# Separate low-part semaphores for the two splits of the normalised activations, and an earlier batch hand-over across PE, ScalarE and VectorE

A Trainium2 kernel in raw Bass, reviewed for correctness before it was run.

## The reference

~~~python
import numpy as np
import jax
import jax.numpy as jnp
def _softmax(x, axis=-1):
    return jax.nn.softmax(x, axis=axis)
def _gelu(x):
    return jax.nn.gelu(x, approximate=True)
def _silu(x):
    return jax.nn.silu(x)
def _sigmoid(x):
    return jax.nn.sigmoid(x)
def _layernorm(x, axis=-1, eps=1e-05):
    m = jnp.mean(x, axis=axis, keepdims=True)
    v = jnp.var(x, axis=axis, keepdims=True)
    return (x - m) / jnp.sqrt(v + eps)
def _scatter_add(tgt, idx, src, axis=0):
    return tgt.at[idx].add(src)
def _segment_sum(src, seg, n):
    return jax.ops.segment_sum(src, seg, n)
kernel_name = 'mk_recurrent_d1_jaxref_r8_6585af'
def setup_inputs(seed: int=0):
    np.random.seed(seed)
    _w = jnp.asarray
    def _L0_attn_setup():
        import jax, jax.numpy as jnp
        import numpy as np
        B, N, D_MODEL, H, D_HEAD = (1, 256, 128, 16, 64)
        A0, A1, LIM = (1.0, 1.0, 1.0)
        def _fastmax_causal_p1(q, k, v):
            qn = jnp.max(jnp.linalg.norm(q, axis=-1), axis=-1)[..., None, None]
            kn = jnp.max(jnp.linalg.norm(k, axis=-1), axis=-1)[..., None, None]
            q = LIM * q / qn
            k = LIM * k / kn
            n = q.shape[2]
            kv = jnp.cumsum(k[..., :, None] * v[..., None, :], axis=2)
            num = A0 * jnp.cumsum(v, axis=2) + A1 * jnp.einsum('bhnd,bhnde->bhne', q, kv)
            ksum = jnp.cumsum(k, axis=2)
            den = A0 * jnp.arange(1, n + 1, dtype=q.dtype) + A1 * jnp.einsum('bhnd,bhnd->bhn', q, ksum)
            return num / den[..., None]
        key = jax.random.key(seed)
        ks = jax.random.split(key, 6)
        s = 1.0 / np.sqrt(D_MODEL).astype(np.float32)
        return {'X': jax.random.normal(ks[0], (B, N, D_MODEL), jnp.float32), 'Wq': jax.random.normal(ks[1], (H * D_HEAD, D_MODEL), jnp.float32) * s, 'Wk': jax.random.normal(ks[2], (H * D_HEAD, D_MODEL), jnp.float32) * s, 'Wv': jax.random.normal(ks[3], (H * D_HEAD, D_MODEL), jnp.float32) * s, 'Wo': jax.random.normal(ks[4], (D_MODEL, H * D_HEAD), jnp.float32) * s, 'bo': jnp.zeros((D_MODEL,), jnp.float32)}
    _L0_attn_in = _L0_attn_setup()
    def _L0_ffn_setup():
        import jax, jax.numpy as jnp
        import numpy as np
        DIM = 128
        HIDDEN = 384
        SCALE = 1.0 / 127.0
        def _dequant(w_int, dtype):
            return w_int.astype(dtype) * jnp.asarray(SCALE, dtype)
        key = jax.random.key(seed)
        k_x, k_g, k_u, k_d = jax.random.split(key, 4)
        x = jax.random.normal(k_x, (4, 256, DIM), dtype=jnp.float32)
        w_gate = jax.random.randint(k_g, (HIDDEN, DIM), -127, 128, dtype=jnp.int32)
        w_up = jax.random.randint(k_u, (HIDDEN, DIM), -127, 128, dtype=jnp.int32)
        w_down = jax.random.randint(k_d, (DIM, HIDDEN), -127, 128, dtype=jnp.int32)
        return {'x': x, 'w_gate': w_gate, 'w_up': w_up, 'w_down': w_down}
    _L0_ffn_in = _L0_ffn_setup()
    _d = {'L0_attn_X': _L0_attn_in['X'], 'L0_attn_Wq': _L0_attn_in['Wq'], 'L0_attn_Wk': _L0_attn_in['Wk'], 'L0_attn_Wv': _L0_attn_in['Wv'], 'L0_attn_Wo': _L0_attn_in['Wo'], 'L0_attn_bo': _L0_attn_in['bo'], 'L0_ffn_w_gate': _L0_ffn_in['w_gate'], 'L0_ffn_w_up': _L0_ffn_in['w_up'], 'L0_ffn_w_down': _L0_ffn_in['w_down']}
    _x0 = _d['L0_attn_X']
    _d['L0_attn_X'] = jax.random.normal(jax.random.fold_in(jax.random.key(seed), 1), (16, 512, 128), dtype=_x0.dtype)
    del _x0
    return _d
def reference(L0_attn_X, L0_attn_Wq, L0_attn_Wk, L0_attn_Wv, L0_attn_Wo, L0_attn_bo, L0_ffn_w_gate, L0_ffn_w_up, L0_ffn_w_down):
    def _L0_attn_ref(X, Wq, Wk, Wv, Wo, bo):
        import jax, jax.numpy as jnp
        import numpy as np
        B, N, D_MODEL, H, D_HEAD = (1, 256, 128, 16, 64)
        A0, A1, LIM = (1.0, 1.0, 1.0)
        def _fastmax_causal_p1(q, k, v):
            qn = jnp.max(jnp.linalg.norm(q, axis=-1), axis=-1)[..., None, None]
            kn = jnp.max(jnp.linalg.norm(k, axis=-1), axis=-1)[..., None, None]
            q = LIM * q / qn
            k = LIM * k / kn
            n = q.shape[2]
            kv = jnp.cumsum(k[..., :, None] * v[..., None, :], axis=2)
            num = A0 * jnp.cumsum(v, axis=2) + A1 * jnp.einsum('bhnd,bhnde->bhne', q, kv)
            ksum = jnp.cumsum(k, axis=2)
            den = A0 * jnp.arange(1, n + 1, dtype=q.dtype) + A1 * jnp.einsum('bhnd,bhnd->bhn', q, ksum)
            return num / den[..., None]
        b, n, _ = X.shape
        def heads(W):
            return (X @ W.T).reshape(b, n, H, D_HEAD).transpose(0, 2, 1, 3)
        q, k, v = (heads(Wq), heads(Wk), heads(Wv))
        vh = _fastmax_causal_p1(q, k, v)
        vh = vh.transpose(0, 2, 1, 3).reshape(b, n, H * D_HEAD)
        return vh @ Wo.T + bo
    def _L0_ffn_ref(x, w_gate, w_up, w_down):
        import jax, jax.numpy as jnp
        import numpy as np
        DIM = 128
        HIDDEN = 384
        SCALE = 1.0 / 127.0
        def _dequant(w_int, dtype):
            return w_int.astype(dtype) * jnp.asarray(SCALE, dtype)
        wg = _dequant(w_gate, x.dtype)
        wu = _dequant(w_up, x.dtype)
        wd = _dequant(w_down, x.dtype)
        gate = jnp.einsum('bsd,hd->bsh', x, wg)
        up = jnp.einsum('bsd,hd->bsh', x, wu)
        h = jax.nn.silu(gate) * up
        return jnp.einsum('bsh,dh->bsd', h, wd)
    x = L0_attn_X
    xn = _layernorm(x, axis=-1)
    s = _L0_attn_ref(xn, L0_attn_Wq, L0_attn_Wk, L0_attn_Wv, L0_attn_Wo, L0_attn_bo)
    g = _silu(_L0_ffn_ref(xn, L0_ffn_w_gate, L0_ffn_w_up, L0_ffn_w_down))
    x = x + s * g
    return x
_drawn_inputs = setup_inputs
def setup_inputs(seed=0):
    import zlib
    import numpy as np
    out = dict(_drawn_inputs(seed))
    spreads = {'L0_attn_bo': (0.0, 0.1)}
    factors = {}
    for name, (base, spread) in spreads.items():
        noise = np.random.default_rng([zlib.crc32(name.encode()), seed]).standard_normal(out[name].shape)
        drawn = base * np.exp(spread * noise) if base else spread * noise
        out[name] = jnp.asarray(drawn.astype(out[name].dtype))
    for name, factor in factors.items():
        out[name] = (out[name] * factor).astype(out[name].dtype)
    return out
~~~

## The kernel before

This version passed the check below.

Parts that the change does not touch are left out, as marked.

~~~python
from contextlib import ExitStack
import concourse.bass as bass
from concourse import mybir
ALU = mybir.AluOpType
ACT = mybir.ActivationFunctionType
AX = mybir.AxisListType
F32 = mybir.dt.float32
F32R = mybir.dt.float32r
F16 = mybir.dt.float16
I32 = mybir.dt.int32
P = 128
DH = 64
VE = DH + 1
LN_EPS = 1e-5
DEQUANT = 1.0 / 127.0
X_SCALE = 64.0
V_LOG = 9
V_SCALE = 2.0 ** V_LOG
W_SCALE = 256.0
def build(nc, X, WqT, WkT, WvT, WoT, bo, WgT, WuT, WdT, out):
    NB, N, D = X.shape
    HD = WqT.shape[1]
    FF = WgT.shape[1]
    C = N // P
    NP = HD // P
    NF = FF // P
    assert D == P and N == C * P and C == 4 and NP == 8 and NF == 3
    x_dram = X.rearrange("b (c p) d -> b p c d", p=P)
    out_dram = out.rearrange("b (c p) d -> b p c d", p=P)
    with ExitStack() as ctx:
        def sb(name, shape, dt=F32):
            return ctx.enter_context(nc.sbuf_tensor(name, shape, dt))
        def pb(name):
            return ctx.enter_context(nc.psum_tensor(name, [P, 512], F32))
        def sem(name):
            return ctx.enter_context(nc.semaphore(name))
# ... lines 37 to 86 left out
        xn = sb("xn", [P, C, D])
        xr_hi = sb("xr_hi", [P, N], F32R)
        xr_lo = sb("xr_lo", [P, N], F32R)
        xh_hi = sb("xh_hi", [P, N], F16)
        xh_lo = sb("xh_lo", [P, N], F16)
# ... lines 92 to 126 left out
        b_oT = pb("b_oT")
        b_x = pb("b_x")
        b_y = pb("b_y")
        def o_bank(i):
# ... lines 131 to 141 left out
        row_sq_ps = sem("row_sq_ps")
        wv_sq_ready = sem("wv_sq_ready")
        ones_r_ready = sem("ones_r_ready")
        diag_ready = sem("diag_ready")
        down_ps = sem("down_ps")
        wv_scaled = sem("wv_scaled")
        ffn_scaled = sem("ffn_scaled")
        wo_scaled = sem("wo_scaled")
        wq_hi_ready = sem("wq_hi_ready")
        wq_lo_ready = sem("wq_lo_ready")
        wk_hi_ready = sem("wk_hi_ready")
        wk_lo_ready = sem("wk_lo_ready")
        wv_hi_ready = sem("wv_hi_ready")
        wv_lo_ready = sem("wv_lo_ready")
        ffn_hi_ready = sem("ffn_hi_ready")
        ffn_lo_ready = sem("ffn_lo_ready")
        wo_hi_ready = sem("wo_hi_ready")
        wo_lo_ready = sem("wo_lo_ready")
        v_pad_ready = sem("v_pad_ready")
        fill_ready = sem("fill_ready")
        pool_const = sem("pool_const")
        zero_fill = sem("zero_fill")
        stats_done = sem("stats_done")
        moment_step = sem("moment_step")
        mean_ready = sem("mean_ready")
        var_ready = sem("var_ready")
        rstd_ready = sem("rstd_ready")
        xn_ready = sem("xn_ready")
        xnT_ps = sem("xnT_ps")
        xr_hi_ready = sem("xr_hi_ready")
        xh_hi_ready = sem("xh_hi_ready")
        x_lo_ready = sem("x_lo_ready")
        x_res_ready = sem("x_res_ready")
        q_ps = sem("q_ps")
        q_ready = sem("q_ready")
        q_sq_ready = sem("q_sq_ready")
        k_ps = sem("k_ps")
        k_ready = sem("k_ready")
        k_sq_ready = sem("k_sq_ready")
        v_ps = sem("v_ps")
        v_hi_ready = sem("v_hi_ready")
        v_lo_ready = sem("v_lo_ready")
        v1_ready = sem("v1_ready")
        v_sum_a = sem("v_sum_a")
        v_sum_ready = sem("v_sum_ready")
        sum_hi_ready = sem("sum_hi_ready")
        sum_lo_ready = sem("sum_lo_ready")
        norms_ps = sem("norms_ps")
        norm_max_ready = sem("norm_max_ready")
        norm_cols_ready = sem("norm_cols_ready")
        nb_ready = sem("nb_ready")
        norm_sq_ready = sem("norm_sq_ready")
        norm_inv_ready = sem("norm_inv_ready")
        q_norm_ready = sem("q_norm_ready")
        k_tok_ps = sem("k_tok_ps")
        k_tok_ready = sem("k_tok_ready")
        state_ps = sem("state_ps")
        state_part = sem("state_part")
        scores_ps = sem("scores_ps")
        weights_ready = sem("weights_ready")
        w16_hi0_ready = sem("w16_hi0_ready")
        w16_hi1_ready = sem("w16_hi1_ready")
        w16_lo0_ready = sem("w16_lo0_ready")
# ... lines 205 to 224 left out
        def some(count):
            return not isinstance(count, int) or count > 0
        def batches(eng, body):
            body(0, True, False)
# ... lines 229 to 233 left out
        def _(sp):
# ... lines 235 to 247 left out
            sp.dma_start(bo_col[:, :], bo.rearrange("(p o) -> p o", o=1)).then_inc(wo_in, 16)
            def body(b, first, last):
                if not first:
                    store(b - 1)
                if not last:
                    sp.wait_ge(x_res_ready, b + 1)
                    sp.wait_ge(xn_ready, b + 1)
# ... lines 255 to 259 left out
        def _(pool):
# ... lines 261 to 294 left out
            def value_sums_lo(n):
                pool.wait_ge(sum_hi_ready, n + 1)
                if some(n):
                    pool.wait_ge(o_ps, 2 * n)
                pool.tensor_tensor(sum_lo[:, :, :, :], v_sum[:, :, :, :], sum_hi[:, :, :, :], ALU.subtract)\
                    .then_inc(sum_lo_ready, 1)
            def weights_lo0(u):
                pool.wait_ge(w16_hi0_ready, u + 1)
                if some(2 * u):
                    pool.wait_ge(o_ps, 2 * u)
                pool.tensor_tensor(w_lo[:, 0], weights[:, 0], w_hi[:, 0], ALU.subtract).then_inc(w16_lo0_ready, 1)
            def invert_norms(n):
                pool.wait_ge(norm_sq_ready, n + 1)
                if some(n):
                    pool.wait_ge(q_norm_ready, n)
                pool.tensor_tensor(norm_inv[:, :], norm_sq[:, :], minus_half[:, 0:2], ALU.pow)\
                    .then_inc(norm_inv_ready, 1)
            def values_lo(n, par):
                pool.wait_ge(v_hi_ready, n + 1)
                pool.wait_ge(v1_ready, n + 1)
                if some(2 * n - 2):
                    pool.wait_ge(o_ps, 2 * n - 2)
                pool.tensor_tensor(v_lo[:, par, :, :, 0:DH].rearrange("p c h e -> p (c h) e"),
                                   v1[:, :, :, 0:DH].rearrange("p c h e -> p (c h) e"),
                                   v_hi[:, par, :, :, 0:DH].rearrange("p c h e -> p (c h) e"),
                                   ALU.subtract).then_inc(v_lo_ready, 1)
            pool.wait_ge(pool_const, 16)
            pool.wait_ge(fill_ready, 2)
# ... lines 323 to 328 left out
            for i, (lo, w, hi) in enumerate((
                    (wg_p[1][:, :], wg[:, :], wg_p[0][:, :]), (wu_p[1][:, :], wu[:, :], wu_p[0][:, :]),
                    (wd_p[1][:, :, :], wd[:, :, :], wd_p[0][:, :, :]))):
                pool.wait_ge(ffn_hi_ready, i + 1)
                pool.tensor_tensor(lo, w, hi.bitcast(F32), ALU.subtract).then_inc(ffn_lo_ready, 1)
            pool.wait_ge(pool_const, 18)
            pool.wait_ge(v_pad_ready, 3)
# ... lines 336 to 338 left out
            value_sums_lo(0)
            def body(b, first, last):
                for t in range(NP):
                    u = b * NP + t
                    weights_lo0(u)
                    if t == 5 and not last:
                        ln_rstd_of(b + 1)
                    if not (last and t == NP - 1):
                        value_sums(u + 1)
                        invert_norms(u + 1)
# ... lines 349 to 352 left out
        def _(pe):
# ... lines 354 to 358 left out
            def tile(parts, t):
                return [w[:, t * P:(t + 1) * P] for w in parts]
            xr = (xr_hi[:, :], xr_lo[:, :])
            def qk_weights(half):
                pe.wait_ge(wq_hi_ready, half)
# ... lines 364 to 414 left out
            def scores(u):
# ... lines 416 to 419 left out
                for h in range(2):
# ... lines 421 to 424 left out
                    mm.then_inc(scores_ps, 1)
            def attend_sums(u, par):
                pe.wait_ge(weights_ready, 2 * u + 2)
                pe.wait_ge(v_hi_ready, u + 1)
                pe.wait_ge(v_lo_ready, u + 1)
                pe.wait_ge(sum_lo_ready, u + 1)
                pe.matmul(o_bank(0)[:, 1], w_ones[:, :], v_hi[:, par, 0], start=True, stop=False,
                          skip_group_check=True)
                pe.matmul(o_bank(0)[:, 1], w_ones[:, :], v_lo[:, par, 0], start=False, stop=False,
                          skip_group_check=True)
                pe.matmul(o_bank(1), w_ones[:, :], sum_hi[:, :, :, :], start=True, stop=False,
# ... lines 436 to 438 left out
            def attend_states(u):
                pe.wait_ge(state_part, 6 * (u + 1))
                for c in range(1, C):
                    pe.matmul(o_bank(c // 2)[:, c % 2], q_norm[:, c * P:(c + 1) * P], state[:, c - 1],
                              start=False, stop=False, skip_group_check=True)
            def attend_own(u, par):
                pe.wait_ge(w16_lo0_ready, u + 1)
                pe.wait_ge(w16_lo1_ready, u + 1)
                for i in range(2):
                    for c in range(2 * i, 2 * i + 2):
                        for h in range(2):
                            mm = split_product(o_bank(i)[:, c % 2, h], (w_hi[:, h, c], w_lo[:, h, c]),
                                               (v_hi[:, par, c, h, :], v_lo[:, par, c, h, :]), start=False)
                    mm.then_inc(o_ps, 1)
            def turn_outputs(u):
                pe.wait_ge(o_ready, 2 * (u + 1))
                if some(u):
                    pe.wait_ge(oT_lo_ready, u)
                for c in range(C):
                    mm = pe.transpose(b_oT[:, c * P:(c + 1) * P], o[:, c].rearrange("p h e -> p (h e)"), ident[:, :])
                mm.then_inc(oT_ps, 1)
            def project_out(u, t, mixed_before):
                pe.wait_ge(oT_hi_ready, u + 1)
                pe.wait_ge(oT_lo_ready, u + 1)
                if t == 0:
                    if some(mixed_before):
                        pe.wait_ge(mixed_ready, mixed_before)
                split_product(b_y[:, :], [w[:, t, :] for w in wo_p], (oT_hi[:, :], oT_lo[:, :]),
                              start=(t == 0), stop=(t == NP - 1)).then_inc(y_part, 1)
            def ffn_gate(b, f):
                if f == 0:
                    if some(b):
                        pe.wait_ge(gate_ready, b)
                else:
                    pe.wait_ge(hidden_ready, b * NF + f)
                split_product(b_x[:, :], tile(wg_p, f), xr).then_inc(gate_h_ps, 1)
            def ffn_up(b, f):
                pe.wait_ge(silu_h_ready, b * NF + f + 1)
                if f == 0 and some(b):
                    pe.wait_ge(out_ready, b)
                split_product(b_x[:, :], tile(wu_p, f), xr).then_inc(up_ps, 1)
            def ffn_down(b, last):
                if not last:
                    pe.wait_ge(xh_hi_ready, b + 2)
                    pe.wait_ge(x_lo_ready, 2 * b + 4)
                for f in range(NF):
                    pe.wait_ge(hid_hi_ready, b * NF + f + 1)
                    pe.wait_ge(hid_lo_ready, b * NF + f + 1)
                    mm = split_product(b_x[:, :], [w[:, f, :] for w in wd_p], (hid_hi[:, f, :], hid_lo[:, f, :]),
                                       start=(f == 0), stop=(f == NF - 1))
                mm.then_inc(ffn_ps, 1)
            def turn_xn(b):
                pe.wait_ge(xn_ready, b + 1)
                if some(b * NF):
                    pe.wait_ge(hidden_ready, b * NF)
                for c in range(C):
                    mm = pe.transpose(b_x[:, c * P:(c + 1) * P], xn[:, c, :], ident[:, :])
                mm.then_inc(xnT_ps, 1)
            def turn_mixed(b, silu_count):
                pe.wait_ge(mixed_ready, b + 1)
                pe.wait_ge(silu_h_ready, silu_count)
                for c in range(C):
                    mm = pe.transpose(b_x[:, c * P:(c + 1) * P], mixed[:, c * P:(c + 1) * P], ident[:, :])
                mm.then_inc(final_ps, 1)
            pe.wait_ge(pool_const, 16)
            pe.wait_ge(fill_ready, 2)
            pe.wait_ge(wv_sq_ready, 1)
            for t in range(NP):
                mm = pe.matmul(b_y[:, t:t + 1], wv_sq[:, t * P:(t + 1) * P], ones[:, 0:1], start=True, stop=True)
            mm.then_inc(row_sq_ps, 1)
            turn_xn(0)
            pe.wait_ge(ones_r_ready, 1)
            for i in range(2):
                pe.wait_ge(diag_ready, i + 1)
                pe.matmul(b_s[i][:, :], ones_r[:, :], down_diag[:, 4 * i:4 * i + 4, :], start=True, stop=True)\
                    .then_inc(down_ps, 1)
            pe.wait_ge(xh_hi_ready, 1)
            pe.wait_ge(x_lo_ready, 2)
            qk_weights(1)
            project_qk(0, 0)
            v_weights(1)
            project_v(0, 0)
            pe.wait_ge(pool_const, 18)
            norms(0)
            keys_by_token(0)
            spread_norms(0)
            states(0)
            def body(b, first, last):
                for t in range(NP):
                    u = b * NP + t
                    par = t % 2
                    nt = (t + 1) % NP
                    more = not (last and t == NP - 1)
                    scores(u)
                    if more:
                        if t == NP - 1:
                            pe.wait_ge(xh_hi_ready, b + 2)
                            pe.wait_ge(x_lo_ready, 2 * b + 4)
                        if first and t == 3:
                            qk_weights(2)
                        project_qk(u + 1, nt)
                        if first and t == 3:
                            v_weights(2)
                        project_v(u + 1, nt)
                    if not (first and t == 0):
                        turn_outputs(u - 1)
                    if t == 1 and not first:
                        turn_mixed(b - 1, b * NF + 1)
                    attend_sums(u, par)
                    if more:
                        norms(u + 1)
                    attend_states(u)
                    if more:
                        keys_by_token(u + 1)
                        spread_norms(u + 1)
                    attend_own(u, par)
                    if t == 6 and not last:
                        turn_xn(b + 1)
                    if first and t == 1:
                        pe.wait_ge(wo_hi_ready, 1)
                        pe.wait_ge(wo_lo_ready, 1)
                    if not (first and t == 0):
                        project_out(u - 1, (t - 1) % NP, b)
                    if more:
                        states(u + 1)
                    if first and t in (0, 1, 7):
                        ffn_weights(min(t, 2) + 1)
                    if t in (0, 2, 4):
                        ffn_gate(b, t // 2)
                    if t in (1, 3, 5):
                        ffn_up(b, t // 2)
                    if t == 7:
                        ffn_down(b, last)
            batches(pe, body)
            turn_outputs(NB * NP - 1)
            project_out(NB * NP - 1, NP - 1, NB - 1)
            pe.wait_ge(gate_ready, NB)
            turn_mixed(NB - 1, NB * NF)
        @block.scalar
        def _(act):
            def split_hi(out, value, ready, scale=1.0):
                act.activation(out, value, ACT.Copy, scale=scale).then_inc(ready, 1)
            def copy_qk(n):
                act.wait_ge(q_ps, n + 1)
                if some(n):
                    act.wait_ge(scores_ps, 2 * n)
                act.activation(qT[:, :], b_q[:, :], ACT.Copy).then_inc(q_ready, 1)
                act.wait_ge(k_ps, n + 1)
                if some(n):
                    act.wait_ge(norms_ps, n)
                act.activation(kT[:, :], b_k[:, :], ACT.Copy).then_inc(k_ready, 1)
                act.activation(q_sq[:, :], b_q[:, :], ACT.Square).then_inc(q_sq_ready, 1)
            def copy_v(n, par):
                act.wait_ge(v_ps, n + 1)
                act.activation(v_hi[:, par, :, :, 0:DH].rearrange("p c h e -> p (c h) e"),
                               b_v[:, :].rearrange("p (c e) -> p c e", e=DH), ACT.Copy, scale=1.0 / X_SCALE)\
                    .then_inc(v_hi_ready, 1)
# ... lines 596 to 616 left out
            def copy_oT(u):
# ... lines 618 to 620 left out
                act.activation(oT_hi[:, :], b_oT[:, :], ACT.Copy).then_inc(oT_hi_ready, 1)
            def copy_xnT(b):
                act.wait_ge(xnT_ps, b + 1)
                if some(b * NP):
                    act.wait_ge(v_ps, b * NP)
                if some(b * NF):
                    act.wait_ge(up_ps, b * NF)
                act.activation(xr_hi[:, :], b_x[:, :], ACT.Copy).then_inc(xr_hi_ready, 1)
                act.activation(xh_hi[:, :], b_x[:, :], ACT.Copy, scale=X_SCALE).then_inc(xh_hi_ready, 1)
            def silu_hidden(b, f):
                act.wait_ge(gate_h_ps, b * NF + f + 1)
                if some(b * NF + f):
                    act.wait_ge(hidden_ready, b * NF + f)
                act.activation(silu_gate[:, :], b_x[:, :], ACT.Silu).then_inc(silu_h_ready, 1)
            def hidden_hi(b, f):
                act.wait_ge(hidden_ready, b * NF + f + 1)
# ... lines 637 to 643 left out
            act.wait_ge(wk_in, 16)
            act.activation(wk_p[0][:, halves[0]], wk[:, halves[0]], ACT.Copy).then_inc(wk_hi_ready, 1)
            copy_xnT(0)
            act.activation(wq_p[0][:, halves[1]], wq[:, halves[1]], ACT.Copy).then_inc(wq_hi_ready, 1)
            act.activation(wk_p[0][:, halves[1]], wk[:, halves[1]], ACT.Copy).then_inc(wk_hi_ready, 1)
            for i in range(2):
                act.wait_ge(wv_scaled, i + 1)
                act.activation(wv_p[0][:, halves[i]], wv_s[:, halves[i]], ACT.Copy).then_inc(wv_hi_ready, 1)
            for i, (part, w) in enumerate(((wg_p[0][:, :], wg[:, :]), (wu_p[0][:, :], wu[:, :]),
                                           (wd_p[0][:, :, :], wd[:, :, :]))):
                act.wait_ge(ffn_scaled, i + 1)
                act.activation(part, w, ACT.Copy).then_inc(ffn_hi_ready, 1)
            act.wait_ge(v_pad_ready, 3)
            copy_qk(0)
            copy_v(0, 0)
            copy_k_tok(0)
            value_sums_hi(0)
            act.wait_ge(wo_scaled, 1)
            act.activation(wo_p[0][:, :, :], wo_s[:, :, :], ACT.Copy).then_inc(wo_hi_ready, 1)
            def body(b, first, last):
                for t in range(NP):
                    u = b * NP + t
                    more = not (last and t == NP - 1)
                    weights_hi0(u)
                    if more:
                        copy_qk(u + 1)
                    if not (first and t == 0):
                        copy_oT(u - 1)
                    if more:
                        copy_v(u + 1, (t + 1) % 2)
                        copy_k_tok(u + 1)
                    if t in (2, 4, 6):
                        hidden_hi(b, t // 2 - 1)
                    if more:
                        value_sums_hi(u + 1)
                    if t == 6 and not last:
                        copy_xnT(b + 1)
                    if t in (0, 2, 4):
                        silu_hidden(b, t // 2)
                    if t == 7:
                        act.wait_ge(ffn_ps, b + 1)
                        if some(b):
                            act.wait_ge(mixed_ready, b)
                        act.activation(gate[:, :], b_x[:, :], ACT.Silu).then_inc(gate_ready, 1)
            batches(act, body)
            copy_oT(NB * NP - 1)
        @block.vector
        def _(dve):
            def ln_statistics(b):
                dve.wait_ge(x_loaded, 16 * (b + 1))
                for c in range(C):
                    dve.bn_stats(ln_stats[:, c, :], x_in[:, c, :]).then_inc(stats_done, 1)
            def ln_moments(b):
                dve.wait_ge(stats_done, (b + 1) * C)
                dve.tensor_tensor(ln_gap[:, :], ln_stats[:, :, 1], ln_stats[:, :, 4], ALU.subtract)\
                    .then_inc(moment_step, 1)
                dve.tensor_tensor(ln_sum[:, :], ln_stats[:, :, 1], ln_stats[:, :, 4], ALU.add)\
                    .then_inc(moment_step, 1)
                dve.tensor_tensor(ln_dev[:, :], ln_stats[:, :, 2], ln_stats[:, :, 5], ALU.add)\
                    .then_inc(moment_step, 1)
                dve.wait_ge(moment_step, 5 * b + 3)
                dve.scalar_tensor_tensor(out=ln_gap2[:, :], in0=ln_gap[:, :], scalar=0.25, in1=ln_gap[:, :],
                                         op0=ALU.mult, op1=ALU.mult).then_inc(moment_step, 1)
                dve.tensor_scalar(ln_dev2[:, :], ln_dev[:, :], 1.0 / D, LN_EPS, ALU.mult, ALU.add)\
                    .then_inc(moment_step, 1)
                dve.tensor_scalar(ln_mean[:, :], ln_sum[:, :], 0.5, None, ALU.mult).then_inc(mean_ready, 1)
                dve.wait_ge(moment_step, 5 * b + 5)
                dve.tensor_tensor(ln_var[:, :], ln_dev2[:, :], ln_gap2[:, :], ALU.add).then_inc(var_ready, 1)
            def ln_apply(b):
                dve.wait_ge(rstd_ready, b + 1)
                dve.wait_ge(mean_ready, b + 1)
                if some(b):
                    dve.wait_ge(xnT_ps, b)
                for c in range(C):
                    last = dve.tensor_scalar(xn[:, c, :], x_in[:, c, :], ln_mean[:, c:c + 1], ln_rstd[:, c:c + 1],
                                             ALU.subtract, ALU.mult)
                last.then_inc(xn_ready, 1)
            def split_xn(b):
                dve.wait_ge(xr_hi_ready, b + 1)
                dve.wait_ge(xh_hi_ready, b + 1)
                dve.tensor_tensor(xr_lo[:, :], b_x[:, :], xr_hi[:, :].bitcast(F32), ALU.subtract)\
                    .then_inc(x_lo_ready, 1)
                dve.scalar_tensor_tensor(out=xh_lo[:, :], in0=b_x[:, :], scalar=X_SCALE, in1=xh_hi[:, :],
                                         op0=ALU.mult, op1=ALU.subtract).then_inc(x_lo_ready, 1)
            def normalise_q(n):
                dve.wait_ge(norm_inv_ready, n + 1)
                dve.wait_ge(q_ready, n + 1)
                if some(2 * n):
                    dve.wait_ge(o_ps, 2 * n)
                dve.tensor_scalar(q_norm[:, :], qT[:, :], norm_inv[:, 0:1], norm_inv[:, 1:2], ALU.mult, ALU.mult)\
                    .then_inc(q_norm_ready, 1)
            def make_weights(u, h):
                dve.wait_ge(scores_ps, 2 * u + h + 1)
                if h == 0 and some(u):
                    dve.wait_ge(w16_lo0_ready, u)
                dve.scalar_tensor_tensor(out=weights[:, h], in0=b_s[h][:, :].rearrange("p (c q) -> p c q", c=C),
                                         scalar=W_SCALE, in1=causal_all, op0=ALU.add, op1=ALU.mult)\
                    .then_inc(weights_ready, 1)
            causal_all = causal[:, :].rearrange("p (o q) -> p o q", o=1).to_broadcast([P, C, P])
            def split_weights1(u):
                dve.wait_ge(weights_ready, 2 * u + 2)
                if some(2 * u):
                    dve.wait_ge(o_ps, 2 * u)
                dve.tensor_copy(w_hi[:, 1], weights[:, 1]).then_inc(w16_hi1_ready, 1)
                dve.wait_ge(w16_hi1_ready, u + 1)
                dve.tensor_tensor(w_lo[:, 1], weights[:, 1], w_hi[:, 1], ALU.subtract).then_inc(w16_lo1_ready, 1)
            def outputs_lo(u):
                dve.wait_ge(oT_hi_ready, u + 1)
                dve.tensor_tensor(oT_lo[:, :], b_oT[:, :], oT_hi[:, :].bitcast(F32), ALU.subtract)\
                    .then_inc(oT_lo_ready, 1)
            def hidden_lo(b, f):
                dve.wait_ge(hid_hi_ready, b * NF + f + 1)
                dve.tensor_tensor(hid_lo[:, f, :], hidden[:, :], hid_hi[:, f, :].bitcast(F32), ALU.subtract)\
                    .then_inc(hid_lo_ready, 1)
            def normalise(u):
                for i in range(2):
                    dve.wait_ge(o_ps, 2 * u + i + 1)
# ... lines 761 to 763 left out
                for i in range(2):
                    dve.wait_ge(rden_ready, 2 * u + i + 1)
                    dve.tensor_tensor(o[:, 2 * i:2 * i + 2], o_bank(i)[:, :, :, 0:DH],
                                      rden[:, 2 * i:2 * i + 2].to_broadcast([P, 2, 2, DH]), ALU.mult)\
                        .then_inc(o_ready, 1)
            def reduce_norms(n):
# ... lines 770 to 772 left out
                if some(n):
                    dve.wait_ge(nb_ready, n)
                dve.tensor_scalar(norm_cols[:, :], norm_pick[:, :], norm_max[:, :], None, ALU.mult)\
                    .then_inc(norm_cols_ready, 1)
            def sum_states(n, c):
# ... lines 778 to 794 left out
            def mix(b):
# ... lines 796 to 799 left out
                dve.scalar_tensor_tensor(out=mixed[:, :], in0=b_y[:, :], scalar=bo_col[:, :], in1=gate[:, :],
                                         op0=ALU.add, op1=ALU.mult).then_inc(mixed_ready, 1)
            def add_residual(b):
                dve.wait_ge(final_ps, b + 1)
                dve.wait_ge(x_res_ready, b + 1)
                if some(16 * b):
                    dve.wait_ge(out_stored, 16 * b)
                dve.tensor_tensor(out_sb[:, :, :].rearrange("p c d -> p (c d)"), b_x[:, :],
                                  x_res[:, :, :].rearrange("p c d -> p (c d)"), ALU.add).then_inc(out_ready, 1)
            def keep_x(b):
# ... lines 810 to 812 left out
            def square_k(n):
                dve.wait_ge(k_ready, n + 1)
                if some(n):
                    dve.wait_ge(norms_ps, n)
                dve.tensor_tensor(k_sq[:, :], kT[:, :], kT[:, :], ALU.mult).then_inc(k_sq_ready, 1)
            def multiply_up(b, f):
                dve.wait_ge(up_ps, b * NF + f + 1)
                dve.tensor_tensor(hidden[:, :], b_x[:, :], silu_gate[:, :], ALU.mult)\
                    .then_inc(hidden_ready, 1)
            ln_statistics(0)
# ... lines 823 to 836 left out
            dve.wait_ge(scale_step, 4)
            dve.tensor_scalar(exp_down[:, :], exp_half[:, :], -1.0, 254.0 + V_LOG, ALU.mult, ALU.add)\
                .then_inc(scale_step, 1)
            dve.tensor_scalar(exp_up[:, :], exp_half[:, :], -1.0 * V_LOG, None, ALU.add).then_inc(scale_step, 1)
            dve.wait_ge(scale_step, 6)
            dve.tensor_scalar(scale_down[:, :], exp_down[:, :], 23, None, ALU.logical_shift_left)\
                .then_inc(scale_step, 1)
            dve.tensor_scalar(scale_up[:, :], exp_up[:, :], 23, None, ALU.logical_shift_left)\
                .then_inc(scale_step, 1)
            dve.wait_ge(scale_step, 8)
            dve.wait_ge(pool_const, 1)
            down_col = scale_down[:, :].bitcast(F32).rearrange("p (t o) -> p t o", o=1)
            up_col = scale_up[:, :].bitcast(F32).rearrange("p (t o) -> p t o", o=1)
            for i in range(2):
                dve.tensor_tensor(down_diag[:, 4 * i:4 * i + 4, :],
                                  ident[:, :].rearrange("p (o q) -> p o q", o=1).to_broadcast([P, 4, P]),
                                  down_col[:, 4 * i:4 * i + 4].to_broadcast([P, 4, P]), ALU.mult)\
                    .then_inc(diag_ready, 1)
            def qk_lo(i):
                cols = halves[i]
                dve.wait_ge(wq_hi_ready, i + 1)
                dve.tensor_tensor(wq_p[1][:, cols], wq[:, cols], wq_p[0][:, cols].bitcast(F32), ALU.subtract)\
                    .then_inc(wq_lo_ready, 1)
                dve.wait_ge(wk_hi_ready, i + 1)
                dve.tensor_tensor(wk_p[1][:, cols], wk[:, cols], wk_p[0][:, cols].bitcast(F32), ALU.subtract)\
                    .then_inc(wk_lo_ready, 1)
            def v_lo_part(i):
                cols = halves[i]
                dve.wait_ge(wv_hi_ready, i + 1)
                dve.tensor_tensor(wv_p[1][:, cols], wv_s[:, cols], wv_p[0][:, cols], ALU.subtract)\
                    .then_inc(wv_lo_ready, 1)
            for i in range(2):
                dve.wait_ge(down_ps, i + 1)
                dve.tensor_tensor(wv_s[:, halves[i]], wv[:, halves[i]], b_s[i][:, :], ALU.mult)\
                    .then_inc(wv_scaled, 1)
            split_xn(0)
            qk_lo(0)
            v_lo_part(0)
            dve.wait_ge(ffn_in, 48)
            for dst, src in ((wg[:, :], wg_i[:, :]), (wu[:, :], wu_i[:, :]), (wd[:, :, :], wd_i[:, :, :])):
                dve.tensor_scalar(dst, src, DEQUANT, None, ALU.mult).then_inc(ffn_scaled, 1)
            qk_lo(1)
            dve.wait_ge(pool_const, 18)
            dve.wait_ge(v_pad_ready, 3)
            square_k(0)
            reduce_norms(0)
            copy_norms(0)
            normalise_q(0)
            v_lo_part(1)
            dve.wait_ge(wo_in, 32)
            dve.tensor_tensor(wo_s[:, :, :], wo[:, :, :], up_col.to_broadcast([P, NP, D]), ALU.mult)\
                .then_inc(wo_scaled, 1)
            def body(b, first, last):
                for t in range(NP):
                    u = b * NP + t
                    more = not (last and t == NP - 1)
                    sum_states(u, 0)
                    make_weights(u, 0)
                    sum_states(u, 1)
                    if t == 7:
                        sum_states(u, 2)
                    make_weights(u, 1)
                    if t != 7:
                        sum_states(u, 2)
                    split_weights1(u)
                    if more:
                        square_k(u + 1)
                    if t in (2, 4, 6):
                        multiply_up(b, t // 2 - 1)
                    if more:
                        reduce_norms(u + 1)
                    if not (first and t == 0):
                        outputs_lo(u - 1)
                    if more:
                        copy_norms(u + 1)
                    if t == 1 and not first:
                        add_residual(b - 1)
                    if t in (3, 5):
                        hidden_lo(b, t // 2 - 1)
                    if t == 2:
                        keep_x(b)
                    if more:
                        normalise_q(u + 1)
                    normalise(u)
                    if t == 7:
                        hidden_lo(b, NF - 1)
                    if t == 3 and not last:
                        ln_statistics(b + 1)
                    if t == 4 and not last:
                        ln_moments(b + 1)
                    if t == 5 and not last:
                        ln_apply(b + 1)
                    if t == 6 and not last:
                        split_xn(b + 1)
                    if t == 0 and not first:
                        mix(b - 1)
                    if first and t == 0:
                        dve.wait_ge(wo_hi_ready, 1)
                        dve.tensor_tensor(wo_p[1][:, :, :], wo_s[:, :, :], wo_p[0][:, :, :].bitcast(F32),
                                          ALU.subtract).then_inc(wo_lo_ready, 1)
            batches(dve, body)
            outputs_lo(NB * NP - 1)
            mix(NB - 1)
            add_residual(NB - 1)
def kernel(L0_attn_X, L0_attn_Wq, L0_attn_Wk, L0_attn_Wv, L0_attn_Wo, L0_attn_bo,
           L0_ffn_w_gate, L0_ffn_w_up, L0_ffn_w_down):
    import numpy as np
    import concourse.bacc as bacc
    from concourse.bass_utils import run_bass_kernel_spmd
    arrays = {
        "X": np.ascontiguousarray(L0_attn_X),
        "WqT": np.ascontiguousarray(np.asarray(L0_attn_Wq).T),
        "WkT": np.ascontiguousarray(np.asarray(L0_attn_Wk).T),
        "WvT": np.ascontiguousarray(np.asarray(L0_attn_Wv).T),
        "WoT": np.ascontiguousarray(np.asarray(L0_attn_Wo).T),
        "bo": np.ascontiguousarray(L0_attn_bo),
        "WgT": np.ascontiguousarray(np.asarray(L0_ffn_w_gate).T),
        "WuT": np.ascontiguousarray(np.asarray(L0_ffn_w_up).T),
        "WdT": np.ascontiguousarray(np.asarray(L0_ffn_w_down).T),
    }
    nc = bacc.Bacc("TRN2", target_bir_lowering=False, num_devices=1)
    args = [nc.dram_tensor(n, v.shape, mybir.dt.from_np(v.dtype), kind="ExternalInput").ap()
            for n, v in arrays.items()]
    out = nc.dram_tensor("out", arrays["X"].shape, F32, kind="ExternalOutput").ap()
    build(nc, *args, out)
# ... lines 962 to 964 left out
~~~

## The change

The change shortens the hand-over from one batch to the next. The float32r and float16 low parts of the transposed input get their own semaphores, `xr_lo_ready` and `xh_lo_ready`, so the q/k projections can start once the float32r pair is ready and only the v projection waits for the float16 pair. The transpose of the next batch moves ahead of `attend_own`, its ScalarE copies move ahead of `hidden_hi`, and VectorE forms `xr_lo` before `normalise` and `xh_lo` afterwards. `normalise` now also precedes `normalise_q`, so the attention outputs are released sooner.

~~~diff
--- before.py
+++ after.py
@@ -169,9 +169,10 @@
         xn_ready = sem("xn_ready")
         xnT_ps = sem("xnT_ps")
         xr_hi_ready = sem("xr_hi_ready")
         xh_hi_ready = sem("xh_hi_ready")
-        x_lo_ready = sem("x_lo_ready")
+        xr_lo_ready = sem("xr_lo_ready")
+        xh_lo_ready = sem("xh_lo_ready")
         x_res_ready = sem("x_res_ready")
         q_ps = sem("q_ps")
         q_ready = sem("q_ready")
         q_sq_ready = sem("q_sq_ready")
@@ -478,10 +479,10 @@
                     pe.wait_ge(out_ready, b)
                 split_product(b_x[:, :], tile(wu_p, f), xr).then_inc(up_ps, 1)
             def ffn_down(b, last):
                 if not last:
-                    pe.wait_ge(xh_hi_ready, b + 2)
-                    pe.wait_ge(x_lo_ready, 2 * b + 4)
+                    pe.wait_ge(xr_lo_ready, b + 2)
+                    pe.wait_ge(xh_lo_ready, b + 2)
                 for f in range(NF):
                     pe.wait_ge(hid_hi_ready, b * NF + f + 1)
                     pe.wait_ge(hid_lo_ready, b * NF + f + 1)
                     mm = split_product(b_x[:, :], [w[:, f, :] for w in wd_p], (hid_hi[:, f, :], hid_lo[:, f, :]),
@@ -511,12 +512,14 @@
             for i in range(2):
                 pe.wait_ge(diag_ready, i + 1)
                 pe.matmul(b_s[i][:, :], ones_r[:, :], down_diag[:, 4 * i:4 * i + 4, :], start=True, stop=True)\
                     .then_inc(down_ps, 1)
-            pe.wait_ge(xh_hi_ready, 1)
-            pe.wait_ge(x_lo_ready, 2)
+            pe.wait_ge(xr_hi_ready, 1)
+            pe.wait_ge(xr_lo_ready, 1)
             qk_weights(1)
             project_qk(0, 0)
+            pe.wait_ge(xh_hi_ready, 1)
+            pe.wait_ge(xh_lo_ready, 1)
             v_weights(1)
             project_v(0, 0)
             pe.wait_ge(pool_const, 18)
             norms(0)
@@ -531,15 +534,18 @@
                     more = not (last and t == NP - 1)
                     scores(u)
                     if more:
                         if t == NP - 1:
-                            pe.wait_ge(xh_hi_ready, b + 2)
-                            pe.wait_ge(x_lo_ready, 2 * b + 4)
+                            pe.wait_ge(xr_hi_ready, b + 2)
+                            pe.wait_ge(xr_lo_ready, b + 2)
                         if first and t == 3:
                             qk_weights(2)
                         project_qk(u + 1, nt)
                         if first and t == 3:
                             v_weights(2)
+                        if t == NP - 1:
+                            pe.wait_ge(xh_hi_ready, b + 2)
+                            pe.wait_ge(xh_lo_ready, b + 2)
                         project_v(u + 1, nt)
                     if not (first and t == 0):
                         turn_outputs(u - 1)
                     if t == 1 and not first:
@@ -550,11 +556,11 @@
                     attend_states(u)
                     if more:
                         keys_by_token(u + 1)
                         spread_norms(u + 1)
-                    attend_own(u, par)
                     if t == 6 and not last:
                         turn_xn(b + 1)
+                    attend_own(u, par)
                     if first and t == 1:
                         pe.wait_ge(wo_hi_ready, 1)
                         pe.wait_ge(wo_lo_ready, 1)
                     if not (first and t == 0):
@@ -671,14 +677,14 @@
                         copy_oT(u - 1)
                     if more:
                         copy_v(u + 1, (t + 1) % 2)
                         copy_k_tok(u + 1)
+                    if t == 6 and not last:
+                        copy_xnT(b + 1)
                     if t in (2, 4, 6):
                         hidden_hi(b, t // 2 - 1)
                     if more:
                         value_sums_hi(u + 1)
-                    if t == 6 and not last:
-                        copy_xnT(b + 1)
                     if t in (0, 2, 4):
                         silu_hidden(b, t // 2)
                     if t == 7:
                         act.wait_ge(ffn_ps, b + 1)
@@ -717,15 +723,16 @@
                 for c in range(C):
                     last = dve.tensor_scalar(xn[:, c, :], x_in[:, c, :], ln_mean[:, c:c + 1], ln_rstd[:, c:c + 1],
                                              ALU.subtract, ALU.mult)
                 last.then_inc(xn_ready, 1)
-            def split_xn(b):
+            def split_xr(b):
                 dve.wait_ge(xr_hi_ready, b + 1)
+                dve.tensor_tensor(xr_lo[:, :], b_x[:, :], xr_hi[:, :].bitcast(F32), ALU.subtract)\
+                    .then_inc(xr_lo_ready, 1)
+            def split_xh(b):
                 dve.wait_ge(xh_hi_ready, b + 1)
-                dve.tensor_tensor(xr_lo[:, :], b_x[:, :], xr_hi[:, :].bitcast(F32), ALU.subtract)\
-                    .then_inc(x_lo_ready, 1)
                 dve.scalar_tensor_tensor(out=xh_lo[:, :], in0=b_x[:, :], scalar=X_SCALE, in1=xh_hi[:, :],
-                                         op0=ALU.mult, op1=ALU.subtract).then_inc(x_lo_ready, 1)
+                                         op0=ALU.mult, op1=ALU.subtract).then_inc(xh_lo_ready, 1)
             def normalise_q(n):
                 dve.wait_ge(norm_inv_ready, n + 1)
                 dve.wait_ge(q_ready, n + 1)
                 if some(2 * n):
@@ -868,9 +875,10 @@
             for i in range(2):
                 dve.wait_ge(down_ps, i + 1)
                 dve.tensor_tensor(wv_s[:, halves[i]], wv[:, halves[i]], b_s[i][:, :], ALU.mult)\
                     .then_inc(wv_scaled, 1)
-            split_xn(0)
+            split_xr(0)
+            split_xh(0)
             qk_lo(0)
             v_lo_part(0)
             dve.wait_ge(ffn_in, 48)
             for dst, src in ((wg[:, :], wg_i[:, :]), (wu[:, :], wu_i[:, :]), (wd[:, :, :], wd_i[:, :, :])):
@@ -914,11 +922,13 @@
                     if t in (3, 5):
                         hidden_lo(b, t // 2 - 1)
                     if t == 2:
                         keep_x(b)
+                    if t == 6 and not last:
+                        split_xr(b + 1)
+                    normalise(u)
                     if more:
                         normalise_q(u + 1)
-                    normalise(u)
                     if t == 7:
                         hidden_lo(b, NF - 1)
                     if t == 3 and not last:
                         ln_statistics(b + 1)
@@ -926,9 +936,9 @@
                         ln_moments(b + 1)
                     if t == 5 and not last:
                         ln_apply(b + 1)
                     if t == 6 and not last:
-                        split_xn(b + 1)
+                        split_xh(b + 1)
                     if t == 0 and not first:
                         mix(b - 1)
                     if first and t == 0:
                         dve.wait_ge(wo_hi_ready, 1)
~~~

## The check

The check is the build for the chip, then a run in the instruction-level simulator with its race detector on. The run must end, and the outputs must be finite and agree with the reference within bounds. The ways it can end:

A. it passes
B. a data race: two accesses to the same memory (SBUF, PSUM or DRAM) that nothing orders, a PSUM bank conflict among them
C. a semaphore race: a wait that different increments can meet, or an increment or clear that is not ordered with a wait and can change what the wait sees
D. deadlock or hang: instructions wait on each other for ever, whether the build finds the cycle, the simulator stops, or the run times out
E. NaN or inf turns up in an output or on the way
F. wrong values: finite, but they differ from the reference by more than the check allows
G. a read of memory that was never written or still holds another tile's data, or an access out of bounds
H. the build refuses the kernel: no space, an operand or instruction that the hardware rules do not allow, or a check of the builder such as low-precision accumulation
I. the chip stops the program with an error

## The review, before the run

**Least trusted: bank `b_x` between ScalarE and VectorE.** `copy_xnT` reads `b_x` twice in a row. The first activation writes `xr_hi` and increments `xr_hi_ready`; the second writes `xh_hi` and increments `xh_hi_ready`.

The old `split_xn` waited for both semaphores before VectorE's first read of `b_x`. The new `split_xr` has only `dve.wait_ge(xr_hi_ready, b + 1)` and then reads `b_x[:, :]`. Nothing orders that read against ScalarE's second one, `act.activation(xh_hi[:, :], b_x[:, :], ACT.Copy, scale=X_SCALE)`. The wait for `xh_hi_ready` now sits in `split_xh`, after the read.

The overlap is real in time. The semaphore that releases VectorE is raised just as ScalarE moves to its second 512-column read. By the Trainium skill's VectorE and ScalarE pages, each such instruction takes roughly 0.6–0.7 µs. The pattern occurs in the prologue (`split_xr(0)`) and at t = 6 of every batch except the last.

Both reads cover all 128 partitions of one 2 KiB bank. The Trainium skill's PSUM page says two engines in the same bank and quadrant collide even when both only read. No byte is written, so a purely byte-based race check would let it through; a bank check would not.

**Other b_x users: safe.**
- `turn_xn(b+1)` still waits `hidden_ready` 3(b+1), so `multiply_up(b, 2)` has finished reading.
- `ffn_down` waits `xr_lo_ready` and `xh_lo_ready` at b+2. Each implies its high part through VectorE's waits, so all four reads are done.
- `ffn_gate(0, 0)` follows the prologue waits on `xh_hi_ready` and `xh_lo_ready`.

**Counts: safe.** Each new semaphore rises once per batch, so batch b+1 is complete at b+2. The PE waits are 1 in the prologue and b+2 at t = 7. All increments of one semaphore come from one engine.

**Reuse of xr and xh: safe.** ScalarE waits `v_ps` 8(b+1) and `up_ps` 3(b+1) before overwriting. The last q/k projection precedes the last `project_v`, and `ffn_up(b, 2)` is the last FFN reader. The low parts inherit this order through `xr_hi_ready` and `xh_hi_ready`. At t = 7 `project_qk` waits for the xr pair and `project_v` for the xh pair.

**Deadlock: none found.**
- At t = 6, PE reaches `turn_xn` after `spread_norms(u+1)`, and VectorE reaches `split_xr` after `copy_norms(u+1)`.
- `xn_ready` comes from t = 5. `multiply_up(b, 2)` precedes `split_xr` on VectorE.
- ScalarE's `copy_xnT` needs only the transpose and finished projections. `hidden_hi` and `value_sums_hi`, now later on ScalarE, are not needed by `turn_xn`.
- `attend_own(u)` needs `w16_lo0_ready` and `w16_lo1_ready`, which do not depend on the new split order. `normalise` then finds its `o_ps`.

**normalise before normalise_q: safe.** `normalise` can now read `o_bank(0)` while PE fills `o_bank(1)`. Each output is 2·2·65 = 260 fp32, and two of them (520) cannot share a 512-word bank. The final iteration already ran `normalise` without `normalise_q`. The `q_norm` overwrite still waits `o_ps` 2(u+1).

**PE accumulation: safe.** `turn_xn` now falls between `attend_states` and `attend_own`, but it writes `b_x`, not the open output banks.

**Numerics, shapes, dtypes: unchanged.** The operations are identical and only moved. One extra semaphore is a small addition.

Chances: A 0.27, B 0.63, C 0.02, D 0.03, E 0.01, F 0.01, G 0.01, H 0.01, I 0.01.

Forecast: B

## The result

The version failed with a data race.

~~~text
PsumBankConflict: PSUM bank conflict (core 0): DVE READ(b_x) and the earlier Activation READ(b_x) both use PSUM bank 6, partitions 0-31, and nothing orders them: the earlier instruction is Activation instruction #5 and engine DVE is only synchronized with Activation instructions through #4. Two engines may not access one 2048-byte PSUM bank within the same 32-partition quadrant at the same time, reads included and whether or not their bytes overlap (here partitions 0-127 on Activation and 0-127 on DVE): the bank is one single-ported RAM per partition and the hardware does not arbitrate. On trn2 the NEFF runs to completion and NRT reports TRAINIUM_NC_ERROR_TYPE_PSUM_COLLISION (NRT_EXEC_COMPLETED_WITH_ERR, code 1004), a colliding read can return corrupted data and a colliding Activation or DVE write is mostly dropped; measured for every pairing of a PE write, an Activation read or write and a DVE read or write in one block, clean across quadrants and across banks. Order the two with a semaphore wait, or put them on different banks. (neuron-cc's scheduler fences such pairs, in a pass concourse does not run; Tile serializes the accesses to each PSUM bank.)
Prior Instruction I-3478 : ACT Activation out=[dt.float16@xh_hi_set:[[512, 128], [1, 512]]] in=[dt.float32@b_x_set:[[512, 128], [1, 512]], 0, 64, 0] func=ActivationFunctionType.Copy  update:S[xh_hi_ready]++1
Current Instruction I-4257 : DVE TensorTensor wait:S[xr_hi_ready]>=1 out=[dt.float32r@xr_lo_set:[[512, 128], [1, 512]]] in=[dt.float32@b_x_set:[[512, 128], [1, 512]], dt.float32@xr_hi_set:[[512, 128], [1, 512]]] op=AluOpType.subtract  update:S[xr_lo_ready]++1
~~~

## The repair

A later version passed the same check. Against the failing version:

~~~diff
--- before.py
+++ after.py
@@ -720,18 +720,19 @@
                 dve.wait_ge(mean_ready, b + 1)
                 if some(b):
                     dve.wait_ge(xnT_ps, b)
                 for c in range(C):
                     last = dve.tensor_scalar(xn[:, c, :], x_in[:, c, :], ln_mean[:, c:c + 1], ln_rstd[:, c:c + 1],
                                              ALU.subtract, ALU.mult)
                 last.then_inc(xn_ready, 1)
             def split_xr(b):
                 dve.wait_ge(xr_hi_ready, b + 1)
+                dve.wait_ge(xh_hi_ready, b + 1)
                 dve.tensor_tensor(xr_lo[:, :], b_x[:, :], xr_hi[:, :].bitcast(F32), ALU.subtract)\
                     .then_inc(xr_lo_ready, 1)
             def split_xh(b):
                 dve.wait_ge(xh_hi_ready, b + 1)
                 dve.scalar_tensor_tensor(out=xh_lo[:, :], in0=b_x[:, :], scalar=X_SCALE, in1=xh_hi[:, :],
                                          op0=ALU.mult, op1=ALU.subtract).then_inc(xh_lo_ready, 1)
             def normalise_q(n):
                 dve.wait_ge(norm_inv_ready, n + 1)
                 dve.wait_ge(q_ready, n + 1)
~~~

## Why

**The fault.** `copy_xnT` on ScalarE reads the bank `b_x` twice, with no wait between the two instructions:

`act.activation(xr_hi[:, :], b_x[:, :], ACT.Copy).then_inc(xr_hi_ready, 1)`

`act.activation(xh_hi[:, :], b_x[:, :], ACT.Copy, scale=X_SCALE).then_inc(xh_hi_ready, 1)`

Before the change, `split_xn` waited for both `xr_hi_ready` and `xh_hi_ready` before VectorE first read `b_x`. The change split it into two functions and moved each wait to the function that uses the matching SBUF operand. In `split_xr`, only `dve.wait_ge(xr_hi_ready, b + 1)` now stands before the subtraction that reads `b_x[:, :]`. That wait covers the SBUF operand `xr_hi`, but it does not order the PSUM operand against ScalarE's second read, which the dropped wait for `xh_hi_ready` did.

**How the message arises.** The current instruction carries `wait:S[xr_hi_ready]>=1`. The wait value is b + 1, so this is b = 0, which is the call `split_xr(0)` before the main loop.

1. PE transposes into `b_x` and raises `xnT_ps`.
2. ScalarE writes `xr_hi` and raises `xr_hi_ready` to 1. This meets the one wait in `split_xr(0)`; VectorE gets there after its two `wv_s` products.
3. ScalarE starts the second read of `b_x`, for `xh_hi`. This is the tool's prior instruction, `I-3478`.
4. VectorE reads `b_x` for `xr_lo`. This is `I-4257`.

The tool says that VectorE is synchronised with ScalarE through #4, while the prior instruction is #5. This agrees with a wait that reaches the `xr_hi` copy and stops one instruction short. Both accesses cover partitions 0-127 of PSUM bank 6. Both are reads, and the rule still forbids the overlap.

The same two functions run again at t = 6 of every batch but the last, with the same gap. The message shown names only the prologue occurrence.

**The repair.** It adds `dve.wait_ge(xh_hi_ready, b + 1)` to `split_xr`, ahead of the subtraction. The increment of `xh_hi_ready` is attached to ScalarE's second read, so that read has completed before VectorE touches the bank. This is a real ordering between the two engines. It serves the prologue and the t = 6 calls alike, because both go through `split_xr`. The wait inside `split_xh` becomes redundant and harmless.

The price is part of the intended gain, since `xr_lo` now starts after both ScalarE copies. The q/k projections still need not wait for `xh_lo`, and at t = 6 `split_xr` still precedes `normalise`.

**Lines with no part in it.** The repair leaves the two new semaphores, the PE waits, the earlier `turn_xn` and `copy_xnT`, and the swap of `normalise` with `normalise_q` as they were. The repaired version passed with all of them in place.

**What is not settled.** Whether the two reads overlap in time in the prologue, and for how long, is not shown: the tool reports that nothing orders them. Whether any simulated value was affected is not shown either.

## On a chip

Yes, harm is to be expected: the Trainium skill's PSUM page reports that a ScalarE read and a VectorE read of one bank and quadrant at the same time raise `PSUM_COLLISION` with status 1004, and that colliding readers mostly get wrong data. Here that could corrupt `xh_hi`, `xr_lo` or both whenever the two reads overlap, which the code allows; this kernel's own run on a chip is not shown.

## The review in hindsight

The review was right in both letter and cause. The deciding step was to set the old wait list against the new one for the bank rather than for the destination: "The old `split_xn` waited for both semaphores before VectorE's first read of `b_x`. The new `split_xr` has only `dve.wait_ge(xr_hi_ready, b + 1)`". It then asked what ScalarE is doing when that semaphore rises, and found the second read of the same bank.

It also saw that no byte is written, so only the bank rule objects. It named the prologue call `split_xr(0)`, to which the tool's message belongs. The places it closed as safe, including deadlock, counts and the `normalise` swap, are borne out by the repaired version passing with them unchanged.

Its 0.27 for a pass was somewhat generous. Nothing in the code orders the two reads, and the check's own list counts a PSUM bank conflict among the data races.

## What to carry to other kernels

When a wait is split or moved so that a consumer can start earlier, list everything the old wait ordered, not just the operand it is named after. A semaphore raised by a producer's first instruction says nothing about its second. In PSUM, check each bank and 32-partition quadrant for any two engines that can be there at once, and count two reads as a conflict.
